# Combining the folded V halves on GpSimd ahead of the V spectra, and sharing the odd-correlation buffer with the exponentials buffer

A Trainium2 kernel in raw Bass, reviewed for correctness before it was run.

## The reference

~~~python
import numpy as np
import jax
import jax.numpy as jnp
def _softmax(x, axis=-1):
    return jax.nn.softmax(x, axis=axis)
def _gelu(x):
    return jax.nn.gelu(x, approximate=True)
def _silu(x):
    return jax.nn.silu(x)
def _sigmoid(x):
    return jax.nn.sigmoid(x)
def _layernorm(x, axis=-1, eps=1e-05):
    m = jnp.mean(x, axis=axis, keepdims=True)
    v = jnp.var(x, axis=axis, keepdims=True)
    return (x - m) / jnp.sqrt(v + eps)
def _scatter_add(tgt, idx, src, axis=0):
    return tgt.at[idx].add(src)
def _segment_sum(src, seg, n):
    return jax.ops.segment_sum(src, seg, n)
kernel_name = 'mk_flamingo_gated_d1_seqx_r2_bb7289'
def setup_inputs(seed: int=0):
    np.random.seed(seed)
    _w = jnp.asarray
    def _rec_inputs():
        import jax
        import jax.numpy as jnp
        _rk = jax.random.key(seed)
        x = -0.000125 + 0.9999 * jax.random.normal(jax.random.fold_in(_rk, 1), (8, 512, 2048), jnp.float32)
        _lenS = 512 - jax.random.randint(jax.random.fold_in(_rk, 7), (8,), 0, max(1, 512 // 4) + 1, jnp.int32)
        _lenS2 = 512 - jax.random.randint(jax.random.fold_in(_rk, 8), (8,), 0, max(1, 512 // 4) + 1, jnp.int32)
        _ctx_4096P = jax.random.normal(jax.random.fold_in(_rk, 11), (8, 16, 2048), jnp.float32)
        _ctx_4096c = jax.random.dirichlet(jax.random.fold_in(_rk, 511), 0.3 * jnp.ones((16,), jnp.float32), (8, 512))
        _ctx_4096t = jnp.einsum('bsk,bkd->bsd', _ctx_4096c, _ctx_4096P)
        _ctx_4096t = _ctx_4096t * jax.lax.rsqrt(jnp.mean(jnp.square(_ctx_4096t)) + 1e-12) * 0.953939
        ctx_4096 = -1.52775e-05 + 0.999936 * (_ctx_4096t + 0.3 * jax.random.normal(jax.random.fold_in(_rk, 611), (8, 512, 2048), jnp.float32))
        _g = jax.random.normal(jax.random.fold_in(_rk, 9001), (2, 1), jnp.float32)
        _g = jnp.sign(_g) * jnp.maximum(jnp.abs(_g), 1.0) + (_g == 0) * 1.0
        g_xattn = _g[0]
        g_ffn = _g[1]
        return (x, ctx_4096, g_xattn, g_ffn)
    x, ctx_4096, g_xattn, g_ffn = _rec_inputs()
    def _L0_xattn_setup():
        import jax, jax.numpy as jnp
        import numpy as np
        H = 8
        C = 2
        def _autocorrelation(Q, K, V):
            B, L, D = Q.shape
            d = D // H
            q = Q.reshape(B, L, H, d).transpose(0, 2, 1, 3)
            k = K.reshape(B, L, H, d).transpose(0, 2, 1, 3)
            v = V.reshape(B, L, H, d).transpose(0, 2, 1, 3)
            qf = jnp.fft.fft(q, axis=2)
            kf = jnp.fft.fft(k, axis=2)
            corr = jnp.fft.ifft(qf * jnp.conj(kf), axis=2).real
            topk = int(C * np.log(L))
            w, idx = jax.lax.top_k(corr.transpose(0, 1, 3, 2), topk)
            w = jax.nn.softmax(w, axis=-1)
            pos = jnp.arange(L)[:, None]
            out = jnp.zeros_like(v)
            for i in range(topk):
                g = jnp.minimum(idx[:, :, None, :, i] + pos, L - 1)
                out = out + w[:, :, None, :, i] * jnp.take_along_axis(v, g, axis=2)
            return out.transpose(0, 2, 1, 3).reshape(B, L, D)
        key = jax.random.key(seed)
        k1, k2, k3 = jax.random.split(key, 3)
        B, L, D = (16, 256, 2048)
        Q = jax.random.normal(k1, (B, L, D), dtype=jnp.float32)
        K = jax.random.normal(k2, (B, L, D), dtype=jnp.float32)
        V = jax.random.normal(k3, (B, L, D), dtype=jnp.float32)
        return {'Q': Q, 'K': K, 'V': V}
    _L0_xattn_all = _L0_xattn_setup()
    _L0_xattn_in = {k: v for k, v in _L0_xattn_all.items() if k in ()}
    del _L0_xattn_all
    def _L0_ffn_setup():
        import jax, jax.numpy as jnp
        import numpy as np
        B, S, D, O, E, R = (4, 1024, 2048, 2048, 8, 16)
        SCALING = 32.0 / 16.0
        MAX_THRESHOLD = 0.125
        key = jax.random.key(seed)
        ks = jax.random.split(key, 8)
        return {'x': jax.random.normal(ks[0], (B, S, D), jnp.float32), 'W_base': jax.random.normal(ks[1], (O, D), jnp.float32) * (1.0 / np.sqrt(D)), 'b_base': jax.random.normal(ks[2], (O,), jnp.float32) * 0.02, 'W_gate': jax.random.normal(ks[3], (E, D), jnp.float32) * (1.0 / np.sqrt(D)), 'W_thr': jax.random.normal(ks[4], (D,), jnp.float32) * (1.0 / np.sqrt(D)), 'b_thr': jax.random.normal(ks[5], (1,), jnp.float32) * 0.02, 'A_w': jax.random.normal(ks[6], (E, R, D), jnp.float32) * (1.0 / np.sqrt(D)), 'B_w': jax.random.normal(ks[7], (E, O, R), jnp.float32) * (1.0 / np.sqrt(R))}
    _L0_ffn_all = _L0_ffn_setup()
    _L0_ffn_in = {k: v for k, v in _L0_ffn_all.items() if k in ('W_base', 'b_base', 'W_gate', 'W_thr', 'b_thr', 'A_w', 'B_w')}
    del _L0_ffn_all
    return {'x': x, 'ctx_4096': ctx_4096, 'g_xattn': g_xattn, 'g_ffn': g_ffn, 'L0_ffn_W_base': _L0_ffn_in['W_base'], 'L0_ffn_b_base': _L0_ffn_in['b_base'], 'L0_ffn_W_gate': _L0_ffn_in['W_gate'], 'L0_ffn_W_thr': _L0_ffn_in['W_thr'], 'L0_ffn_b_thr': _L0_ffn_in['b_thr'], 'L0_ffn_A_w': _L0_ffn_in['A_w'], 'L0_ffn_B_w': _L0_ffn_in['B_w']}
def reference(x, ctx_4096, g_xattn, g_ffn, L0_ffn_W_base, L0_ffn_b_base, L0_ffn_W_gate, L0_ffn_W_thr, L0_ffn_b_thr, L0_ffn_A_w, L0_ffn_B_w):
    import jax
    import jax.numpy as jnp
    def _L0_xattn_ref(Q, K, V):
        import jax, jax.numpy as jnp
        import numpy as np
        H = 8
        C = 2
        def _autocorrelation(Q, K, V):
            B, L, D = Q.shape
            d = D // H
            q = Q.reshape(B, L, H, d).transpose(0, 2, 1, 3)
            k = K.reshape(B, L, H, d).transpose(0, 2, 1, 3)
            v = V.reshape(B, L, H, d).transpose(0, 2, 1, 3)
            qf = jnp.fft.fft(q, axis=2)
            kf = jnp.fft.fft(k, axis=2)
            corr = jnp.fft.ifft(qf * jnp.conj(kf), axis=2).real
            topk = int(C * np.log(L))
            w, idx = jax.lax.top_k(corr.transpose(0, 1, 3, 2), topk)
            w = jax.nn.softmax(w, axis=-1)
            pos = jnp.arange(L)[:, None]
            out = jnp.zeros_like(v)
            for i in range(topk):
                g = jnp.minimum(idx[:, :, None, :, i] + pos, L - 1)
                out = out + w[:, :, None, :, i] * jnp.take_along_axis(v, g, axis=2)
            return out.transpose(0, 2, 1, 3).reshape(B, L, D)
        return _autocorrelation(Q, K, V)
    def _L0_ffn_ref(x, W_base, b_base, W_gate, W_thr, b_thr, A_w, B_w):
        import jax, jax.numpy as jnp
        import numpy as np
        B, S, D, O, E, R = (4, 1024, 2048, 2048, 8, 16)
        SCALING = 32.0 / 16.0
        MAX_THRESHOLD = 0.125
        base = jnp.einsum('bsd,od->bso', x, W_base) + b_base
        xf = x.reshape(-1, D)
        gate = jax.nn.softmax(xf @ W_gate.T, axis=-1)
        thr = jax.nn.sigmoid(xf @ W_thr + b_thr[0]) * MAX_THRESHOLD
        adapted = gate - thr[:, None]
        selected = (adapted >= 0).astype(x.dtype)
        w = adapted * selected
        wsum = jnp.sum(w, axis=-1, keepdims=True)
        wsum = jnp.where(wsum == 0, jnp.ones_like(wsum), wsum)
        w = w / wsum
        h = jnp.einsum('nd,erd->ner', xf, A_w)
        moe = jnp.einsum('ner,ne,eor->no', h, w, B_w) * SCALING
        return base + moe.reshape(base.shape)
    x = x + jnp.tanh(g_xattn[0]) * _L0_xattn_ref(_layernorm(x, axis=-1), ctx_4096, ctx_4096)
    x = x + jnp.tanh(g_ffn[0]) * _L0_ffn_ref(_layernorm(x, axis=-1), L0_ffn_W_base, L0_ffn_b_base, L0_ffn_W_gate, L0_ffn_W_thr, L0_ffn_b_thr, L0_ffn_A_w, L0_ffn_B_w)
    return x
_drawn_inputs = setup_inputs
def setup_inputs(seed=0):
    import zlib
    import numpy as np
    out = dict(_drawn_inputs(seed))
    spreads = {}
    factors = {'L0_ffn_b_base': 5.933}
    for name, (base, spread) in spreads.items():
        noise = np.random.default_rng([zlib.crc32(name.encode()), seed]).standard_normal(out[name].shape)
        drawn = base * np.exp(spread * noise) if base else spread * noise
        out[name] = jnp.asarray(drawn.astype(out[name].dtype))
    for name, factor in factors.items():
        out[name] = (out[name] * factor).astype(out[name].dtype)
    return out
~~~

## The kernel before

This version passed the check below.

Parts that the change does not touch are left out, as marked.

~~~python
import concourse.bass as bass
from concourse import mybir
from contextlib import ExitStack
import numpy as np
B, L, D = 8, 512, 2048
C = 512
HALF = L // 2
NCH = D // C
STEPS = B * NCH
CT = C // 128
TT = L // 128
TOPK = int(2 * np.log(L))
EPS = 1e-5
ROWS = B * L // 128
E, R = 8, 16
KD = D // 128
NG = E * R + E + 1
SCALING = 2.0
MAX_THRESHOLD = 0.125
N_SCALE, W_SCALE = 16.0, 64.0
ER, OR, EI, OI = range(4)
Q_COLS, W_COLS, V_COLS, P_COLS, O_COLS = 4 * 2 * 128, 4 * 2 * 128, 6 * 128, 4 * HALF, 4 * 128
Q_AT, W_AT = 0, Q_COLS
V_AT = W_AT + W_COLS
P_AT = V_AT + V_COLS
O_AT = P_AT + P_COLS
I_AT = O_AT + O_COLS
def dft_tables():
    g = np.arange(128)[None, :].astype(np.float64)
    even, odd, half = 2 * np.pi * 2 * g / L, 2 * np.pi * (2 * g + 1) / L, np.pi
    def forward(at):
        at = at[:, None]
        ei = -np.sin(even * at)
        return np.cos(even * at), np.cos(odd * at), ei, -np.sin(odd * at)
    t = np.arange(HALF).astype(np.float64)
    q = np.stack(forward(t - 127.5))
    q[EI, :, 0] = -np.sin(half * (t - 127.5))
    w = np.stack(forward(t))
    w[EI, :, 0] = np.cos(half * t)
    m = 112 - 16 * (np.arange(128) // 16) + np.arange(128) % 16 + 0.5
    v = np.stack(forward(m))
    v[EI, :, 0] = -np.sin(half * m)
    v = np.concatenate([v, -v[OR:OR + 1], -v[OI:OI + 1]])
    def by_block(a, rows):
        return a.reshape(a.shape[0], rows, 128, 128).transpose(2, 0, 1, 3).reshape(128, -1)
    p = np.stack([np.cos(even.T * t), np.cos(odd.T * t), -np.sin(even.T * t), -np.sin(odd.T * t)], axis=1) * 2 / L
    p[0, ER] /= 2
    p[0, EI] = np.cos(half * t) / L
    o = np.stack([np.cos(even.T * m), np.cos(odd.T * m), np.sin(even.T * m), np.sin(odd.T * m)], axis=1) * 2 / L
    o[0, ER] /= 2
    o[0, EI] = -np.sin(half * m) / L
    parts = [by_block(q, 2), by_block(w, 2), by_block(v, 1), p.reshape(128, -1), o.reshape(128, -1), np.eye(128)]
    return (np.concatenate(parts, axis=1).astype(np.float32),)
def newton(dve, step, done, sqrt_done, sqrt_n, var, std, tmp, mean, scale, bias, factor):
    ALU = mybir.AluOpType
# ... lines 56 to 61 left out
    dve.wait_ge(step, done + 3)
    dve.tensor_scalar(tmp[:, :], tmp[:, :], -0.5 * factor, 1.5 * factor, ALU.mult, ALU.add).then_inc(step, 1)
    dve.wait_ge(step, done + 4)
    dve.tensor_tensor(scale[:, :], scale[:, :], tmp[:, :], ALU.mult).then_inc(step, 1)
# ... lines 66 to 68 left out
def flamingo_kernel(nc, x, ctx_v, g_xattn, g_ffn, w_base, b_base, w_gate, w_thr, b_thr, a_w, b_w,
                    tables, out):
    f32, f16 = mybir.dt.float32, mybir.dt.float16
    ALU, ACT, AX = mybir.AluOpType, mybir.ActivationFunctionType, mybir.AxisListType
    ds = bass.ds
    x2 = nc.dram_tensor("x2_scratch", (B, L, D), f32, kind="Internal").ap()
# ... lines 75 to 84 left out
    with whole:
        def sem(name):
            return whole.enter_context(nc.semaphore(name))
        def keep(name, shape, dt=f32):
            return whole.enter_context(nc.sbuf_tensor(name, shape, dt))
# ... lines 90 to 92 left out
        gate_neg = keep("gate_neg", [128, 1])
        norm = keep("norm", [128, D])
        banks = whole.enter_context(nc.psum_tensor("bank", [128, 8, 512], f32))
        bank = [banks[:, n, :] for n in range(8)]
        b_loaded = sem("b_loaded")
        ident_loaded, gates_loaded, gates_ready = sem("ident_loaded"), sem("gates_loaded"), sem("gates_ready")
        with ExitStack() as s:
            def sb(name, shape, dt=f32):
                return s.enter_context(nc.sbuf_tensor(name, shape, dt))
            table = sb("table", [128, I_AT])
            q_tab = table[:, Q_AT:W_AT].rearrange("p (a j g) -> p a j g", a=4, j=2)
            w_tab = table[:, W_AT:V_AT].rearrange("p (a j g) -> p a j g", a=4, j=2)
            v_tab = table[:, V_AT:P_AT].rearrange("p (a g) -> p a g", a=6)
            p_tab = table[:, P_AT:O_AT].rearrange("p (a q) -> p a q", a=4)
            o_tab = table[:, O_AT:I_AT].rearrange("p (a q) -> p a q", a=4)
            xt = sb("xt", [128, TT, C])
            qf = sb("qf", [128, TT, C])
            vt = sb("vt", [128, 4, C])
            v_sym = sb("v_sym", [128, 4, C])
            v_last = sb("v_last", [128, 1, C])
            spec_v1 = sb("spec_v1", [128, 2, 5, C])
            spec_v = sb("spec_v", [128, 2, 5, C])
            prod_a = sb("prod_a", [128, 4, C])
            prod_b = sb("prod_b", [128, 4, C])
            odd_part = sb("odd_part", [128, CT, HALF])
            halves = sb("halves", [128, CT, C])
            corr = sb("corr", [128, CT, C])
            top = sb("top", [128, CT, 16])
            neg_max, w_sum, w_inv = sb("neg_max", [128, CT]), sb("w_sum", [128, CT]), sb("w_inv", [128, CT])
            wt = sb("wt", [128, TT, C])
            spec_o = sb("spec_o", [128, 2, 4, C])
            term = sb("term", [128, 4, 2, C])
            ei_scale = sb("ei_scale", [128, 1])
            xres = sb("xres", [128, 2, 2, 2, C])
            xstat = sb("xstat", [128, TT, C])
            x_stats = sb("x_stats", [128, TT, NCH, 6])
            mv, var, std, tmp = sb("mv", [128, TT, 2]), sb("var", [128, TT]), sb("std", [128, TT]), sb("tmp", [128, TT])
            ln1_scale, ln1_bias = sb("ln1_scale", [128, TT]), sb("ln1_bias", [128, TT])
            v_dc = sb("v_dc", [1, 2, 1, C])
            early = [prod_a[:, :, :], halves[:, :, :], corr[:, :, :], wt[:, :, :]]
            table_loaded = sem("table_loaded")
            ei_scale_set = sem("ei_scale_set")
            x_loaded, v_loaded, v_last_loaded = sem("x_loaded"), sem("v_loaded"), sem("v_last_loaded")
            res_loaded, x2_stored = [sem("res_loaded0"), sem("res_loaded1")], [sem("x2_stored0"), sem("x2_stored1")]
            dc_loaded = [sem("dc_loaded0"), sem("dc_loaded1")]
            early_loaded = [sem(f"early_loaded{n}") for n in range(NCH)]
            xstat_loaded, xstat_used = sem("xstat_loaded"), sem("xstat_used")
            ln1_var, ln1_sqrt, ln1_ready = sem("ln1_var"), sem("ln1_sqrt"), sem("ln1_ready")
            mv_made, ln1_step = sem("mv_made"), sem("ln1_step")
            x_normed, q_folded, v_symmed, v_shifted = sem("x_normed"), sem("q_folded"), sem("v_symmed"), sem("v_shifted")
            q_made, q_used, v_made, v_copied = sem("q_made"), sem("q_used"), sem("v_made"), sem("v_copied")
            prod_made, corr_made, odd_copied, corr_split = (sem("prod_made"), sem("corr_made"), sem("odd_copied"),
                                                            sem("corr_split"))
            max_step, top_ready, exp_made, w_made, w_scaled = (sem("max_step"), sem("top_ready"), sem("exp_made"),
                                                               sem("w_made"), sem("w_scaled"))
            w_turned, w_copied, wspec_made = sem("w_turned"), sem("w_copied"), sem("wspec_made")
            term_made, term_added, dc_added, out_made = (sem("term_made"), sem("term_added"), sem("dc_added"),
                                                         sem("out_made"))
            cos_added, sine_added = sem("cos_added"), sem("sine_added")
            block = s.enter_context(nc.Block())
            LOOP, TURN = (2, STEPS - 6), NCH
            def least(i):
                return i if isinstance(i, int) else LOOP[0]
            def most(i):
                return i if isinstance(i, int) else LOOP[1] - 1
            def steps(eng, step):
                for i in range(LOOP[0]):
                    step(i, i % 2, i % NCH)
                with eng.Fori(0, (LOOP[1] - LOOP[0]) // TURN) as m:
                    for u in range(LOOP[0], LOOP[0] + TURN):
                        step(TURN * m + u, u % 2, u % NCH)
                for i in range(LOOP[1], STEPS + 1):
                    step(i, i % 2, i % NCH)
            def X(par):
                return banks[:, 4 * par:4 * par + 4, :]
            def pair(four, n):
                return four[:, 2 * n:2 * n + 2, :]
            @block.sync
            def _(sp):
                def load_v(i):
                    if least(i) >= 1:
                        sp.wait_ge(v_symmed, 2 * i)
                    b, c = i // NCH, (i % NCH) * C
                    sp.nop(nofuse=True)
# ... lines 177 to 180 left out
                def load_v_last(i):
                    if least(i) >= 1:
                        sp.wait_ge(v_shifted, i)
                    b, c = i // NCH, (i % NCH) * C
                    sp.nop(nofuse=True)
# ... lines 186 to 225 left out
                load_v_last(0)
                sp.dma_start(table[:, :], tables[:, 0:I_AT]).then_inc(table_loaded, 16)
                for n in range(NCH):
                    sp.dma_start(early[n], x_t[0, :, :, n * C:(n + 1) * C]).then_inc(early_loaded[n], 16)
# ... lines 230 to 243 left out
                def step(i, par, phase):
# ... lines 245 to 252 left out
                    if i + 2 < STEPS:
                        load_x(i + 2)
                    if i + 3 < STEPS:
                        load_v(i + 3)
                    if i >= 1:
                        store(i - 1, 1 - par)
                for i in range(STEPS + 1):
                    step(i, i % 2, i % NCH)
                for par in range(2):
                    sp.wait_ge(x2_stored[par], 160 * (STEPS // 2))
            @block.tensor
            def _(pe):
                def v_spectra(n, four):
                    real, imag = pair(four, 0), pair(four, 1)
                    if least(n) >= 2:
                        pe.wait_ge(term_made, 12 * (n - 2) + 10)
                    pe.wait_ge(v_shifted, n + 1)
                    pe.matmul(real[:, 0, :], v_tab[:, ER, :], v_sym[:, 1, :], start=True, stop=True)
                    pe.matmul(real[:, 1, :], v_tab[:, OR, :], v_sym[:, 1, :], start=True, stop=True).then_inc(v_made, 1)
                    if least(n) >= 2:
                        pe.wait_ge(term_made, 12 * (n - 2) + 12)
                    pe.wait_ge(v_symmed, 2 * (n + 1))
                    pe.matmul(imag[:, 0, :], v_tab[:, EI, :], v_sym[:, 3, :], start=True, stop=True)
                    pe.matmul(imag[:, 1, :], v_tab[:, OI, :], v_sym[:, 3, :], start=True, stop=True).then_inc(v_made, 1)
                    pe.wait_ge(v_copied, 4 * n + 1)
                    pe.matmul(real[:, 0, :], v_tab[:, ER, :], v_sym[:, 0, :], start=True, stop=False)
                    pe.matmul(real[:, 0, :], v_tab[:, ER, :], v_sym[:, 1, :], start=False, stop=True)
                    pe.matmul(real[:, 1, :], v_tab[:, OR, :], v_sym[:, 0, :], start=True, stop=False)
                    pe.matmul(real[:, 1, :], v_tab[:, 4, :], v_sym[:, 1, :], start=False, stop=True).then_inc(v_made, 1)
                    pe.wait_ge(v_copied, 4 * n + 2)
                    pe.matmul(imag[:, 0, :], v_tab[:, EI, :], v_sym[:, 2, :], start=True, stop=False)
                    pe.matmul(imag[:, 0, :], v_tab[:, EI, :], v_sym[:, 3, :], start=False, stop=True)
                    pe.matmul(imag[:, 1, :], v_tab[:, OI, :], v_sym[:, 2, :], start=True, stop=False)
                    pe.matmul(imag[:, 1, :], v_tab[:, 5, :], v_sym[:, 3, :], start=False, stop=True).then_inc(v_made, 1)
                def q_spectra(i, four):
                    pe.wait_ge(q_folded, 2 * (i + 1))
                    for half in range(2):
                        pe.wait_ge(v_copied, 4 * i + 3 + half)
                        for row in range(2):
                            for j in range(2):
                                mm = pe.matmul(pair(four, half)[:, row, :], q_tab[:, 2 * half + row, j, :],
                                               qf[:, 2 * row + j, :], start=(j == 0), stop=(j == 1))
                        mm.then_inc(q_made, 1)
                def turn_w(c, four):
                    for y in range(2):
                        if least(c) >= 1:
                            pe.wait_ge(sine_added, 4 * (c - 1) + 2 * (y + 1))
                        for ct in range(CT):
                            if y == 0:
                                pe.wait_ge(w_scaled, 4 * c + ct + 1)
                            for k in range(2):
                                j = 2 * y + k
                                mm = pe.transpose(pair(four, y)[:, k, ct * 128:(ct + 1) * 128],
                                                  corr[:, ct, j * 128:(j + 1) * 128], ident[:, :])
                        mm.then_inc(w_turned, 1)
                def w_spectra(c, mine, other):
                    for y in range(2):
                        for half in range(2):
# ... lines 311 to 322 left out
                            mm.then_inc(wspec_made, 1)
                def correlate(i, four):
                    pe.wait_ge(prod_made, 2 * (i + 1))
                    for ct in range(CT):
# ... lines 327 to 334 left out
                    mm.then_inc(corr_made, 1)
                def out_tiles(c, four, h):
                    if most(c) + 1 < STEPS:
                        pe.wait_ge(corr_split, 2 * (c + 2))
                    pe.wait_ge(term_added, 8 * c + (4 if h == 1 else 8))
                    to = pair(four, 1 - h)
# ... lines 341 to 365 left out
            def _(act):
                def normalise(i):
                    act.wait_ge(x_loaded, 16 * (i + 1))
                    act.wait_ge(ln1_ready, i // NCH + 1)
                    for t in range(TT):
                        act.activation(xt[:, t, :], xt[:, t, :], ACT.Identity, bias=ln1_bias[:, t:t + 1],
                                       scale=ln1_scale[:, t:t + 1]).then_inc(x_normed, 1)
                def copy_v(n, par, four, whole_v):
                    real, imag = pair(four, 0), pair(four, 1)
                    spec = (spec_v if whole_v else spec_v1)[:, par]
                    first = 4 * n + 2 * whole_v
                    if not whole_v and least(n) >= 2:
                        act.wait_ge(term_made, 12 * (n - 1))
                    act.wait_ge(v_made, first + 1)
                    act.activation(spec[:, 0:2, :], real[:, 0:1, :].to_broadcast([128, 2, C]), ACT.Copy)
                    act.activation(spec[:, 2, :], real[:, 1, :], ACT.Copy).then_inc(v_copied, 1)
                    act.wait_ge(v_made, first + 2)
                    act.activation(spec[:, 3, :], imag[:, 0, :], ACT.Copy, scale=ei_scale[:, :])
                    act.activation(spec[:, 4, :], imag[:, 1, :], ACT.Copy)
                    act.wait_ge(v_copied, first + 1)
                    act.activation(spec[0:1, 0, :], imag[0:1, 0, :], ACT.Copy).then_inc(v_copied, 1)
                def copy_w(c, four):
                    if least(c) >= 1:
                        act.wait_ge(wspec_made, 4 * c)
                    for y in range(2):
                        act.wait_ge(w_turned, 2 * c + y + 1)
                        act.activation(wt[:, 2 * y:2 * y + 2, :], pair(four, y), ACT.Copy).then_inc(w_copied, 1)
                def copy_odd(i, four):
                    if least(i) >= 1:
                        act.wait_ge(corr_split, 2 * i)
                    act.wait_ge(corr_made, i + 1)
                    act.activation(odd_part[:, :, :], four[:, :, HALF:C], ACT.Copy).then_inc(odd_copied, 1)
                def exponentials(i):
                    act.wait_ge(top_ready, 1 + 4 * i)
                    for ct in range(CT):
                        act.activation(halves[:, ct, :], corr[:, ct, :], ACT.Exp, bias=neg_max[:, ct:ct + 1])\
                           .then_inc(exp_made, 1)
                def scale_w(i):
                    act.wait_ge(top_ready, 4 * (i + 1))
                    for ct in range(CT):
                        act.activation(corr[:, ct, :], corr[:, ct, :], ACT.Copy, scale=w_inv[:, ct:ct + 1])\
                           .then_inc(w_scaled, 1)
                def deviation(b):
                    act.wait_ge(ln1_var, b + 1)
                    act.activation(std[:, :], var[:, :], ACT.Sqrt).then_inc(ln1_sqrt, 1)
                act.wait_ge(ei_scale_set, 2)
                copy_v(0, 0, X(0), False)
                copy_v(0, 0, X(0), True)
                deviation(0)
                normalise(0)
                act.wait_ge(gates_loaded, 32)
                act.activation(gates[:, :], gates_raw[:, :], ACT.Tanh).then_inc(gates_ready, 1)
                act.wait_ge(gates_ready, 1)
                act.activation(gate_neg[:, :], gates[:, 0:1], ACT.Copy, scale=-1.0).then_inc(gates_ready, 1)
                act.wait_ge(gates_ready, 2)
                def step(i, par, phase):
# ... lines 422 to 440 left out
            def _(dve):
                def shift_v(n):
                    dve.wait_ge(v_last_loaded, 16 * (n + 1))
                    dve.wait_ge(v_symmed, 2 * n + 1)
                    dve.scalar_tensor_tensor(out=v_sym[:, 0:2, :], in0=v_last[:, :, :].to_broadcast([128, 2, C]), scalar=-2.0,
                                             in1=v_sym[:, 0:2, :], op0=ALU.mult, op1=ALU.add).then_inc(v_shifted, 1)
                def q_times_k(i, par, four):
                    k = spec_v[:, par]
                    real, imag = pair(four, 0), pair(four, 1)
# ... lines 450 to 453 left out
                    dve.tensor_tensor(prod_a[:, 0:2, :], real, k[:, 1:3, :], ALU.mult)
                    dve.tensor_tensor(prod_b[:, 2:4, :], real, k[:, 3:5, :], ALU.mult).then_inc(q_used, 1)
                    dve.wait_ge(q_made, 2 * i + 2)
                    dve.tensor_tensor(prod_b[:, 0:2, :], imag, k[:, 3:5, :], ALU.mult)
                    dve.tensor_tensor(prod_a[:, 2:4, :], imag, k[:, 0:3:2, :], ALU.mult).then_inc(q_used, 1)
                def w_times_v(c, par, mine, other, y):
                    v, v1 = spec_v[:, par], spec_v1[:, par]
                    o0r, o0i, o1r, o1i = spec_o[:, 0, 0:2, :], spec_o[:, 0, 2:4, :], spec_o[:, 1, 0:2, :], spec_o[:, 1, 2:4, :]
                    if y == 0:
# ... lines 463 to 466 left out
                        dve.wait_ge(wspec_made, 4 * c + 1)
                        dve.tensor_tensor(o0r, real, v[:, 1:3, :], ALU.mult).then_inc(term_made, 1)
                        dve.tensor_tensor(term[:, 0], real, v[:, 3:5, :], ALU.mult).then_inc(term_made, 1)
                        dve.tensor_tensor(o1r, real, v1[:, 1:3, :], ALU.mult).then_inc(term_made, 1)
                        dve.tensor_tensor(term[:, 1], real, v1[:, 3:5, :], ALU.mult).then_inc(term_made, 1)
                        dve.wait_ge(dc_loaded[par], 16 * (c // 2 + 1))
                        dve.wait_ge(term_made, 12 * c + 3)
                        dve.scalar_tensor_tensor(out=spec_o[0:1, :, 0, :], in0=v_dc[:, par, :, :].to_broadcast([1, 2, C]), scalar=float(L),
                                                 in1=spec_o[0:1, :, 0, :], op0=ALU.mult, op1=ALU.add).then_inc(dc_added, 1)
                        dve.wait_ge(wspec_made, 4 * c + 2)
                        dve.tensor_tensor(term[:, 2], imag, v[:, 3:5, :], ALU.mult).then_inc(term_made, 1)
                        dve.tensor_tensor(o0i, imag, v[:, 0:3:2, :], ALU.mult).then_inc(term_made, 1)
                        dve.tensor_tensor(term[:, 3], imag, v1[:, 3:5, :], ALU.mult).then_inc(term_made, 1)
                        dve.tensor_tensor(o1i, imag, v1[:, 0:3:2, :], ALU.mult).then_inc(term_made, 1)
                    else:
                        real, imag = pair(other, 0), pair(other, 1)
                        dve.wait_ge(wspec_made, 4 * c + 3)
                        dve.wait_ge(term_added, 8 * c + 1)
                        dve.tensor_tensor(term[:, 2], real, v1[:, 1:3, :], ALU.mult).then_inc(term_made, 1)
                        dve.wait_ge(term_added, 8 * c + 2)
                        dve.tensor_tensor(term[:, 0], real, v1[:, 3:5, :], ALU.mult).then_inc(term_made, 1)
                        dve.wait_ge(wspec_made, 4 * c + 4)
                        dve.wait_ge(term_added, 8 * c + 3)
                        dve.tensor_tensor(term[:, 3], imag, v1[:, 3:5, :], ALU.mult).then_inc(term_made, 1)
                        dve.wait_ge(term_added, 8 * c + 4)
                        dve.tensor_tensor(term[:, 1], imag, v1[:, 0:3:2, :], ALU.mult).then_inc(term_made, 1)
                def largest(i, four):
                    if least(i) >= 1:
                        dve.wait_ge(w_turned, 2 * i)
                    dve.wait_ge(odd_copied, i + 1)
                    e = four[:, :, 0:HALF]
                    dve.tensor_tensor(corr[:, :, 0:HALF], e, odd_part[:, :, :], ALU.add).then_inc(corr_split, 1)
                    dve.tensor_tensor(corr[:, :, HALF:C], e, odd_part[:, :, :], ALU.subtract).then_inc(corr_split, 1)
                    base = 12 * i
                    dve.wait_ge(corr_split, 2 * (i + 1))
                    for ct in range(CT):
                        if ct == 0:
                            dve.nop(nofuse=True)
                        dve.max(top[:, ct, 0:8], corr[:, ct, :]).then_inc(max_step, 1)
                    dve.wait_ge(max_step, base + 4)
                    dve.tensor_scalar(neg_max[:, :], top[:, :, 0], -1.0, None, ALU.mult).then_inc(top_ready, 1)
                    for ct in range(CT):
                        dve.match_replace(prod_a[:, ct, :], top[:, ct, 0:8], corr[:, ct, :], -3.0e38)\
                           .then_inc(max_step, 1)
                    for ct in range(CT):
                        dve.wait_ge(max_step, base + 4 + ct + 1)
                        dve.nop(nofuse=True)
                        dve.max(top[:, ct, 8:16], prod_a[:, ct, :]).then_inc(max_step, 1)
                def select(i):
                    for ct in range(CT):
                        dve.wait_ge(max_step, 12 * i + 8 + ct + 1)
                        dve.wait_ge(exp_made, 4 * i + ct + 1)
                        dve.scalar_tensor_tensor(out=corr[:, ct, :], in0=corr[:, ct, :], scalar=top[:, ct, TOPK - 1:TOPK],
                                                 in1=halves[:, ct, :], op0=ALU.is_ge, op1=ALU.mult,
                                                 accum_out=w_sum[:, ct:ct + 1]).then_inc(w_made, 1)
                    dve.wait_ge(w_made, 4 * (i + 1))
                    dve.reciprocal(w_inv[:, :], w_sum[:, :]).then_inc(top_ready, 3)
                def residual(c, par, four):
                    dve.wait_ge(res_loaded[par], 160 * (c // 2 + 1))
                    for h in (1, 0):
# ... lines 527 to 530 left out
                    for n, h in enumerate((1, 0)):
                        dve.wait_ge(cos_added, 2 * c + n + 1)
                        for at, gate in enumerate((gates[:, 0:1], gate_neg[:, :])):
                            dve.scalar_tensor_tensor(out=xres[:, par, h, at, :], in0=pair(four, 1 - h)[:, 1, :], scalar=gate,
                                                     in1=xres[:, par, h, at, :], op0=ALU.mult, op1=ALU.add).then_inc(sine_added, 1)
                def take_stats(n, chunk, early_from=None):
                    if early_from is not None:
# ... lines 538 to 544 left out
                def variance(b):
# ... lines 546 to 550 left out
                    dve.wait_ge(mv_made, b + 1)
                    dve.tensor_scalar(var[:, :], mv[:, :, 1], EPS, None, ALU.add).then_inc(ln1_var, 1)
                def scales(b):
                    newton(dve, ln1_step, 6 * b, ln1_sqrt, b + 1, var, std, tmp, mv[:, :, 0], ln1_scale, ln1_bias, 1.0)
                    dve.wait_ge(ln1_step, 6 * (b + 1))
                    dve.tensor_copy(tmp[:, :], ln1_bias[:, :]).then_inc(ln1_ready, 1)
                def step(i, par, phase):
# ... lines 558 to 569 left out
                    if least(i) >= 1:
                        w_times_v(i - 1, 1 - par, mine, other, 1)
                    if most(i) < STEPS:
                        largest(i, mine)
                        select(i)
# ... lines 575 to 583 left out
                scales(0)
                dve.wait_ge(gates_ready, 2)
                take_stats(NCH, 0)
                steps(dve, step)
            @block.gpsimd
            def _(pool):
                def fold_v(n):
                    pool.wait_ge(v_loaded, 160 * (n + 1))
                    if least(n) >= 1:
                        pool.wait_ge(v_made, 4 * n)
                    pool.tensor_tensor(v_sym[:, 0:2, :], vt[:, 0:2, :], vt[:, 2:4, :], ALU.add).then_inc(v_symmed, 1)
                    pool.tensor_tensor(v_sym[:, 2:4, :], vt[:, 0:2, :], vt[:, 2:4, :], ALU.subtract).then_inc(v_symmed, 1)
                def fold_q(i):
                    if least(i) >= 1:
                        pool.wait_ge(q_made, 2 * i)
                    pool.wait_ge(x_normed, 4 * (i + 1))
                    pool.tensor_tensor(qf[:, 0:2, :], xt[:, 0:2, :], xt[:, 2:4, :], ALU.add).then_inc(q_folded, 1)
                    pool.tensor_tensor(qf[:, 2:4, :], xt[:, 0:2, :], xt[:, 2:4, :], ALU.subtract).then_inc(q_folded, 1)
                def sum_qk(i):
                    pool.wait_ge(q_used, 2 * (i + 1))
                    pool.tensor_tensor(prod_a[:, 0:2, :], prod_a[:, 0:2, :], prod_b[:, 0:2, :], ALU.add)\
                        .then_inc(prod_made, 1)
                    pool.tensor_tensor(prod_a[:, 2:4, :], prod_a[:, 2:4, :], prod_b[:, 2:4, :], ALU.subtract)\
                        .then_inc(prod_made, 1)
                def sum_wv(c):
                    o0r, o0i, o1r, o1i = spec_o[:, 0, 0:2, :], spec_o[:, 0, 2:4, :], spec_o[:, 1, 0:2, :], spec_o[:, 1, 2:4, :]
                    todo = [(o0r, ALU.add, 2, 5, 0), (o0i, ALU.subtract, 0, 6, 0), (o1r, ALU.add, 3, 7, 0),
                            (o1i, ALU.subtract, 1, 8, 0), (o0r, ALU.add, 2, 9, 1), (o0i, ALU.subtract, 0, 10, 2),
                            (o0r, ALU.add, 3, 11, 5), (o0i, ALU.add, 1, 12, 6)]
                    pool.wait_ge(dc_added, c + 1)
                    for to, sign, buffer, made, own in todo:
                        pool.wait_ge(term_made, 12 * c + made)
                        if own:
                            pool.wait_ge(term_added, 8 * c + own)
                        pool.tensor_tensor(to, to, term[:, buffer], sign).then_inc(term_added, 1)
                pool.memset(ei_scale[:, :], 1.0).then_inc(ei_scale_set, 1)
                pool.wait_ge(ei_scale_set, 1)
                pool.memset(ei_scale[0:1, :], 0.0).then_inc(ei_scale_set, 1)
                fold_v(0)
                fold_q(0)
                fold_v(1)
                def step(i, par, phase):
                    if most(i) < STEPS:
                        sum_qk(i)
                    if least(i) >= 1:
                        sum_wv(i - 1)
                    if most(i) + 1 < STEPS:
                        fold_q(i + 1)
                    if most(i) + 2 < STEPS:
                        fold_v(i + 2)
                steps(pool, step)
        with ExitStack() as s:
            def sb(name, shape, dt=f32):
                return s.enter_context(nc.sbuf_tensor(name, shape, dt))
            w_hi, w_lo = sb("w_hi", [128, KD, D], f16), sb("w_lo", [128, KD, D], f16)
            ag_hi, ag_lo = sb("ag_hi", [128, KD, NG], f16), sb("ag_lo", [128, KD, NG], f16)
            b_hi, b_lo = sb("b_hi", [128, D], f16), sb("b_lo", [128, D], f16)
# ... lines 641 to 658 left out
            NW = D // 128
            JOBS = NW + 3
            EARLY = 4
            DESCALE = 1.0 / (N_SCALE * W_SCALE)
# ... lines 663 to 688 left out
            FLOOP = (2, ROWS - 2)
# ... lines 690 to 701 left out
            with nc.Block() as block:
# ... lines 703 to 818 left out
                def _(act):
# ... lines 820 to 832 left out
                    def turned_hi(i):
                        if fleast(i) >= 1:
                            act.wait_ge(base_made, i)
                        for q in range(4):
                            act.wait_ge(turned, 4 * i + q + 1)
                            act.activation(nt_hi[:, 4 * q:4 * q + 4, :].rearrange("p k t -> p (k t)"),
                                           turn_bank[q % 2][:, :], ACT.Copy).then_inc(nt_hi_made, 1)
                    def gating(i):
                        act.wait_ge(logits_made, i + 1)
# ... lines 842 to 851 left out
                    def hw_hi(i):
                        if fleast(i) >= 1:
                            act.wait_ge(dense_made, 4 * i)
                        act.wait_ge(hw_turned, i + 1)
                        act.activation(hwt_hi[:, :], hw_bank[:, 0:128], ACT.Copy).then_inc(hwt_hi_made, 1)
                    def step(i, par):
                        gating(i)
# ... lines 859 to 869 left out
                def _(dve):
                    def weights_lo(first, last):
                        for g in range(first, last):
                            dve.wait_ge(wt_hi, g + 1)
                            dve.scalar_tensor_tensor(out=weight_target(g // 4, g % 4, 1), in0=weight_bank(g // 4, g % 4),
                                                     scalar=W_SCALE, in1=weight_target(g // 4, g % 4, 0), op0=ALU.mult,
                                                     op1=ALU.subtract).then_inc(wt_lo, 1)
                    def statistics(i, x2):
                        for q in range(NCH):
# ... lines 879 to 883 left out
                        dve.wait_ge(ln2_step, LN2_OPS * i + 2)
                        dve.tensor_scalar(var[:, :], mv[:, 1:2], EPS, None, ALU.add).then_inc(ln2_step, 1)
                        if fleast(i) >= 1:
                            dve.wait_ge(normed, i)
                        newton(dve, ln2_step, LN2_OPS * i + 3, ln2_sqrt, i + 1, var, std, tmp, mv[:, 0:1],
                               ln2_scale, ln2_bias, N_SCALE)
                    def turned_lo(i, first, last):
                        if first == 0 and fleast(i) >= 1:
                            dve.wait_ge(base_made, i)
                        for q in range(first, last):
                            dve.wait_ge(nt_hi_made, 4 * i + q + 1)
                            dve.tensor_tensor(nt_lo[:, 4 * q:4 * q + 4, :].rearrange("p k t -> p (k t)"),
                                              turn_bank[q % 2][:, :],
                                              nt_hi[:, 4 * q:4 * q + 4, :].rearrange("p k t -> p (k t)"),
                                              ALU.subtract).then_inc(nt_lo_made, 1)
                    def gating(i):
                        done = [0]
# ... lines 901 to 923 left out
                    def hw_lo(i):
                        if fleast(i) >= 1:
                            dve.wait_ge(dense_made, 4 * i)
                        dve.wait_ge(hwt_hi_made, i + 1)
                        dve.tensor_tensor(hwt_lo[:, :], hw_bank[:, 0:128], hwt_hi[:, :], ALU.subtract).then_inc(hwt_lo_made, 1)
                    def finish(i, par):
                        dve.wait_ge(bias_added, i + 1)
                        for o in range(4):
                            cols = slice(o * 512, (o + 1) * 512)
                            dve.wait_ge(dense_made, 4 * i + o + 1)
                            dve.scalar_tensor_tensor(out=row[:, par, cols], in0=dense[o][:, :], scalar=out_gate[:, :],
                                                     in1=row[:, par, cols], op0=ALU.mult, op1=ALU.add).then_inc(out_ready, 1)
                    def step(i, par):
                        gating(i)
# ... lines 938 to 957 left out
                @block.gpsimd
                def _(pool):
                    def step(i, par):
                        if fmost(i) == 0:
                            pool.wait_ge(x2_loaded[0], 16)
                        pool.wait_ge(normed, i + 1)
                        pool.tensor_tensor(row[:, par, :], row[:, par, :], bias[:, :], ALU.add).then_inc(bias_added, 1)
                    pool.wait_ge(bias_ready, 3)
                    tiles(pool, step)
_INS = ['x', 'ctx_4096', 'g_xattn', 'g_ffn', 'L0_ffn_W_base', 'L0_ffn_b_base', 'L0_ffn_W_gate', 'L0_ffn_W_thr',
        'L0_ffn_b_thr', 'L0_ffn_A_w', 'L0_ffn_B_w']
def kernel(**inputs):
# ... lines 970 to 973 left out
    for name, a in [(n, inputs[n]) for n in _INS] + list(zip(("tables",), dft_tables())):
        a = np.ascontiguousarray(a)
        arrays[f"in_{name}_dram"] = a
        args.append(nc.dram_tensor(f"in_{name}_dram", a.shape, mybir.dt.from_np(a.dtype), kind="ExternalInput").ap())
    out = nc.dram_tensor("out_0_dram", (B, L, D), mybir.dt.float32, kind="ExternalOutput").ap()
# ... lines 979 to 982 left out
~~~

## The change

The second phase of `v_spectra` used two accumulating matmuls per spectrum row, with negated copies of the OR and OI tables. The change forms the sum and the difference of the folded halves once on GpSimd, in a new `join_v`, so each row needs one matmul and the negated tables go away. To pay for the new `v_odd` buffer, `odd_part` becomes a view of the first half of `halves`, which is idle while the odd correlation is live.

~~~diff
--- before.py
+++ after.py
@@ -18,9 +18,9 @@
 SCALING = 2.0
 MAX_THRESHOLD = 0.125
 N_SCALE, W_SCALE = 16.0, 64.0
 ER, OR, EI, OI = range(4)
-Q_COLS, W_COLS, V_COLS, P_COLS, O_COLS = 4 * 2 * 128, 4 * 2 * 128, 6 * 128, 4 * HALF, 4 * 128
+Q_COLS, W_COLS, V_COLS, P_COLS, O_COLS = 4 * 2 * 128, 4 * 2 * 128, 4 * 128, 4 * HALF, 4 * 128
 Q_AT, W_AT = 0, Q_COLS
 V_AT = W_AT + W_COLS
 P_AT = V_AT + V_COLS
 O_AT = P_AT + P_COLS
@@ -39,9 +39,8 @@
     w[EI, :, 0] = np.cos(half * t)
     m = 112 - 16 * (np.arange(128) // 16) + np.arange(128) % 16 + 0.5
     v = np.stack(forward(m))
     v[EI, :, 0] = -np.sin(half * m)
-    v = np.concatenate([v, -v[OR:OR + 1], -v[OI:OI + 1]])
     def by_block(a, rows):
         return a.reshape(a.shape[0], rows, 128, 128).transpose(2, 0, 1, 3).reshape(128, -1)
     p = np.stack([np.cos(even.T * t), np.cos(odd.T * t), -np.sin(even.T * t), -np.sin(odd.T * t)], axis=1) * 2 / L
     p[0, ER] /= 2
@@ -101,22 +100,23 @@
                 return s.enter_context(nc.sbuf_tensor(name, shape, dt))
             table = sb("table", [128, I_AT])
             q_tab = table[:, Q_AT:W_AT].rearrange("p (a j g) -> p a j g", a=4, j=2)
             w_tab = table[:, W_AT:V_AT].rearrange("p (a j g) -> p a j g", a=4, j=2)
-            v_tab = table[:, V_AT:P_AT].rearrange("p (a g) -> p a g", a=6)
+            v_tab = table[:, V_AT:P_AT].rearrange("p (a g) -> p a g", a=4)
             p_tab = table[:, P_AT:O_AT].rearrange("p (a q) -> p a q", a=4)
             o_tab = table[:, O_AT:I_AT].rearrange("p (a q) -> p a q", a=4)
             xt = sb("xt", [128, TT, C])
             qf = sb("qf", [128, TT, C])
             vt = sb("vt", [128, 4, C])
             v_sym = sb("v_sym", [128, 4, C])
+            v_odd = sb("v_odd", [128, 2, C])
             v_last = sb("v_last", [128, 1, C])
             spec_v1 = sb("spec_v1", [128, 2, 5, C])
             spec_v = sb("spec_v", [128, 2, 5, C])
             prod_a = sb("prod_a", [128, 4, C])
             prod_b = sb("prod_b", [128, 4, C])
-            odd_part = sb("odd_part", [128, CT, HALF])
             halves = sb("halves", [128, CT, C])
+            odd_part = halves[:, :, 0:HALF]
             corr = sb("corr", [128, CT, C])
             top = sb("top", [128, CT, 16])
             neg_max, w_sum, w_inv = sb("neg_max", [128, CT]), sb("w_sum", [128, CT]), sb("w_inv", [128, CT])
             wt = sb("wt", [128, TT, C])
@@ -139,8 +139,9 @@
             xstat_loaded, xstat_used = sem("xstat_loaded"), sem("xstat_used")
             ln1_var, ln1_sqrt, ln1_ready = sem("ln1_var"), sem("ln1_sqrt"), sem("ln1_ready")
             mv_made, ln1_step = sem("mv_made"), sem("ln1_step")
             x_normed, q_folded, v_symmed, v_shifted = sem("x_normed"), sem("q_folded"), sem("v_symmed"), sem("v_shifted")
+            v_joined = sem("v_joined")
             q_made, q_used, v_made, v_copied = sem("q_made"), sem("q_used"), sem("v_made"), sem("v_copied")
             prod_made, corr_made, odd_copied, corr_split = (sem("prod_made"), sem("corr_made"), sem("odd_copied"),
                                                             sem("corr_split"))
             max_step, top_ready, exp_made, w_made, w_scaled = (sem("max_step"), sem("top_ready"), sem("exp_made"),
@@ -274,17 +275,14 @@
                     pe.wait_ge(v_symmed, 2 * (n + 1))
                     pe.matmul(imag[:, 0, :], v_tab[:, EI, :], v_sym[:, 3, :], start=True, stop=True)
                     pe.matmul(imag[:, 1, :], v_tab[:, OI, :], v_sym[:, 3, :], start=True, stop=True).then_inc(v_made, 1)
                     pe.wait_ge(v_copied, 4 * n + 1)
-                    pe.matmul(real[:, 0, :], v_tab[:, ER, :], v_sym[:, 0, :], start=True, stop=False)
-                    pe.matmul(real[:, 0, :], v_tab[:, ER, :], v_sym[:, 1, :], start=False, stop=True)
-                    pe.matmul(real[:, 1, :], v_tab[:, OR, :], v_sym[:, 0, :], start=True, stop=False)
-                    pe.matmul(real[:, 1, :], v_tab[:, 4, :], v_sym[:, 1, :], start=False, stop=True).then_inc(v_made, 1)
+                    pe.wait_ge(v_joined, 2 * (n + 1))
+                    pe.matmul(real[:, 0, :], v_tab[:, ER, :], v_sym[:, 0, :], start=True, stop=True)
+                    pe.matmul(real[:, 1, :], v_tab[:, OR, :], v_odd[:, 0, :], start=True, stop=True).then_inc(v_made, 1)
                     pe.wait_ge(v_copied, 4 * n + 2)
-                    pe.matmul(imag[:, 0, :], v_tab[:, EI, :], v_sym[:, 2, :], start=True, stop=False)
-                    pe.matmul(imag[:, 0, :], v_tab[:, EI, :], v_sym[:, 3, :], start=False, stop=True)
-                    pe.matmul(imag[:, 1, :], v_tab[:, OI, :], v_sym[:, 2, :], start=True, stop=False)
-                    pe.matmul(imag[:, 1, :], v_tab[:, 5, :], v_sym[:, 3, :], start=False, stop=True).then_inc(v_made, 1)
+                    pe.matmul(imag[:, 0, :], v_tab[:, EI, :], v_sym[:, 2, :], start=True, stop=True)
+                    pe.matmul(imag[:, 1, :], v_tab[:, OI, :], v_odd[:, 1, :], start=True, stop=True).then_inc(v_made, 1)
                 def q_spectra(i, four):
                     pe.wait_ge(q_folded, 2 * (i + 1))
                     for half in range(2):
                         pe.wait_ge(v_copied, 4 * i + 3 + half)
@@ -393,9 +391,9 @@
                 def copy_odd(i, four):
                     if least(i) >= 1:
                         act.wait_ge(corr_split, 2 * i)
                     act.wait_ge(corr_made, i + 1)
-                    act.activation(odd_part[:, :, :], four[:, :, HALF:C], ACT.Copy).then_inc(odd_copied, 1)
+                    act.activation(odd_part, four[:, :, HALF:C], ACT.Copy).then_inc(odd_copied, 1)
                 def exponentials(i):
                     act.wait_ge(top_ready, 1 + 4 * i)
                     for ct in range(CT):
                         act.activation(halves[:, ct, :], corr[:, ct, :], ACT.Exp, bias=neg_max[:, ct:ct + 1])\
@@ -494,10 +492,10 @@
                     if least(i) >= 1:
                         dve.wait_ge(w_turned, 2 * i)
                     dve.wait_ge(odd_copied, i + 1)
                     e = four[:, :, 0:HALF]
-                    dve.tensor_tensor(corr[:, :, 0:HALF], e, odd_part[:, :, :], ALU.add).then_inc(corr_split, 1)
-                    dve.tensor_tensor(corr[:, :, HALF:C], e, odd_part[:, :, :], ALU.subtract).then_inc(corr_split, 1)
+                    dve.tensor_tensor(corr[:, :, 0:HALF], e, odd_part, ALU.add).then_inc(corr_split, 1)
+                    dve.tensor_tensor(corr[:, :, HALF:C], e, odd_part, ALU.subtract).then_inc(corr_split, 1)
                     base = 12 * i
                     dve.wait_ge(corr_split, 2 * (i + 1))
                     for ct in range(CT):
                         if ct == 0:
@@ -592,8 +590,14 @@
                     if least(n) >= 1:
                         pool.wait_ge(v_made, 4 * n)
                     pool.tensor_tensor(v_sym[:, 0:2, :], vt[:, 0:2, :], vt[:, 2:4, :], ALU.add).then_inc(v_symmed, 1)
                     pool.tensor_tensor(v_sym[:, 2:4, :], vt[:, 0:2, :], vt[:, 2:4, :], ALU.subtract).then_inc(v_symmed, 1)
+                def join_v(n):
+                    pool.wait_ge(v_shifted, n + 1)
+                    pool.wait_ge(v_symmed, 2 * (n + 1))
+                    pool.tensor_tensor(v_odd[:, :, :], v_sym[:, 0:4:2, :], v_sym[:, 1:4:2, :], ALU.subtract).then_inc(v_joined, 1)
+                    pool.wait_ge(v_joined, 2 * n + 1)
+                    pool.tensor_tensor(v_sym[:, 0:4:2, :], v_sym[:, 0:4:2, :], v_sym[:, 1:4:2, :], ALU.add).then_inc(v_joined, 1)
                 def fold_q(i):
                     if least(i) >= 1:
                         pool.wait_ge(q_made, 2 * i)
                     pool.wait_ge(x_normed, 4 * (i + 1))
@@ -619,13 +623,16 @@
                 pool.memset(ei_scale[:, :], 1.0).then_inc(ei_scale_set, 1)
                 pool.wait_ge(ei_scale_set, 1)
                 pool.memset(ei_scale[0:1, :], 0.0).then_inc(ei_scale_set, 1)
                 fold_v(0)
+                join_v(0)
                 fold_q(0)
                 fold_v(1)
                 def step(i, par, phase):
                     if most(i) < STEPS:
                         sum_qk(i)
+                    if most(i) + 1 < STEPS:
+                        join_v(i + 1)
                     if least(i) >= 1:
                         sum_wv(i - 1)
                     if most(i) + 1 < STEPS:
                         fold_q(i + 1)
~~~

## The check

The check is the build for the chip, then a run in the instruction-level simulator with its race detector on. The run must end, and the outputs must be finite and agree with the reference within bounds. The ways it can end:

A. it passes
B. a data race: two accesses to the same memory (SBUF, PSUM or DRAM) that nothing orders, a PSUM bank conflict among them
C. a semaphore race: a wait that different increments can meet, or an increment or clear that is not ordered with a wait and can change what the wait sees
D. deadlock or hang: instructions wait on each other for ever, whether the build finds the cycle, the simulator stops, or the run times out
E. NaN or inf turns up in an output or on the way
F. wrong values: finite, but they differ from the reference by more than the check allows
G. a read of memory that was never written or still holds another tile's data, or an access out of bounds
H. the build refuses the kernel: no space, an operand or instruction that the hardware rules do not allow, or a check of the builder such as low-precision accumulation
I. the chip stops the program with an error

## The review, before the run

**Algebra and layout.** The old real row 1 was OR·v0 + (−OR)·v1, which equals OR·(v0−v1) = OR·`v_odd[:, 0]`. Imag row 1 likewise uses v2−v3 = `v_odd[:, 1]`. The even rows use v0+v1 and v2+v3, written in place. `0:4:2` selects rows 0 and 2, and `1:4:2` selects rows 1 and 3. The existing `k[:, 0:3:2, :]`, paired with two-row operands, shows that stepped slices round up. `V_COLS`, `a=4` and the shortened `v` agree (4·128 columns), and later offsets derive from them. Only fp32 rounding order changes.

**Space.** `v_odd` costs 4 KiB per partition, the old `odd_part` returns 4 KiB, and the table shrinks by 1 KiB.

**`v_sym` rows 0 and 2.** The first join waits `v_shifted, n + 1` (DVE done) and `v_symmed, 2 * (n + 1)` (both folds landed). The second join overwrites its sources only after `v_joined, 2 * n + 1`. Early PE matmuls may overlap it, but they read rows 1 and 3 only. This is disjoint by bytes, though a detector using bounding ranges would complain. Late matmuls wait `v_joined, 2 * (n + 1)`. `fold_v(n+1)` waits `v_made, 4 * (n + 1)`, which follows the last reads and transitively the join.

**`v_odd` reuse.** `join_v(n)` follows `fold_v(n)` on GpSimd, and that waits `v_made, 4 * n`. PE has then read the previous `v_odd`.

**Counts.** `v_joined` gains 2 per n. `join_v(0)` plus n = 1..31 from steps 0..30 makes 32 calls, matching 32 `v_spectra` calls and reaching 64. Only GpSimd increments it, and the second increment follows a wait on the first. The loop covers i = 2..25, so the `most(i) + 1 < STEPS` guard is uniform there.

**`odd_part` over `halves`.**
- `exponentials(i)` against the odd reads in `largest(i)`: it waits `top_ready, 1 + 4 * i`, which DVE raises after its own `corr_split, 2 * (i + 1)` wait. Both reads are done.
- `copy_odd(i)` against `select(i-1)` reading `halves`: the visible `corr_split, 2 * i` wait is not enough alone. However, `corr_made, i + 1` comes after `w_spectra(i-1)`, which shares the `mine` banks and is consumed before `largest`. That needs `copy_w`, `turn_w` and `scale_w(i-1)`, and `scale_w` waits `top_ready, 4 * i`, raised by the reciprocal after all four selects. The order is transitive.
- The early DMA into `halves` is consumed by the initial statistics, before `q_times_k(0)` and hence before `corr_made` = 1.

**PSUM.** Each matmul is now a single start/stop group in its own bank. The overwrite still waits `v_copied` 4n+1 or 4n+2.

**Deadlock: the least trusted place.** GpSimd now runs `join_v(i+1)` before `sum_wv(i-1)`, while DVE's `w_times_v(i-1, …, 1)` waits `term_added, 8 * c + 1` from that sum. If DVE called `shift_v(i+1)` after this second half, the two would block each other at i = 1.

The call is in omitted lines, so its position must be inferred. `fold_v(1)` follows `fold_q(0)`, which needs `scales(0)`, and nothing after `scales(0)` shifts V before `steps`. So `shift_v(1)` belongs to step 0 and `shift_v(i+1)` to step i. `v_spectra(i+1)` waits at the fine counts `12 * (n - 2) + 10` and `+ 12`, so it is meant to start as that second half drains. That favours a shift in the omitted block ahead of it.

With that order the chain closes. `fold_v(i+1)` ended GpSimd step i−1, and the first half needs `w_spectra(i-1)`, older sums and the `dc_loaded` load. `sum_qk(i)` needs `q_spectra(i)`, which precedes `v_spectra(i+1)` on PE. In the prologue, `join_v(0)` needs `shift_v(0)`, which ACT's order already forces before `scales(0)`.

**GpSimd self-dependence.** The Trainium skill's "GPSIMD Engine Reference" warns that consecutive Pool instructions do not synchronise the cores. Here each core reads only its own partitions, and explicit waits stand between the dependent operations.

Chances: A 0.83, B 0.05, C 0.01, D 0.07, E 0.005, F 0.015, G 0.005, H 0.01, I 0.005.

Forecast: A

## The result

The version passed the check. It also gave the right result on a Trainium2 chip.

## An earlier try

An earlier version of this change failed with a data race:

~~~text
RaceCondition: Single-core race (core 0)
READ(v_sym) without proper synchronization with prior op WRITE(v_sym) which is Pool instruction #9, but this READ is only synchronized with Pool instructions through #8.
Prior Instruction I-5099 :  PL TensorTensor out=[dt.float32@v_sym_set+1024:[[2048, 128], [1, 1024]]] in=[dt.float32@vt_set:[[2048, 128], [1, 1024]], dt.float32@vt_set+1024:[[2048, 128], [1, 1024]]] op=AluOpType.subtract  update:S[v_symmed]++1
Current Instruction I-1592 :  PE Matmult out=[dt.float32@bank_set+1024:[[4096, 128], [1, 512]]] in=[dt.float32@v_sym_set+1536:[[2048, 128], [1, 512]], dt.float32@table_set+2304:[[4096, 128], [1, 128]]] start_tensor_calc=True stop_tensor_calc=True tile_size=(128, 128) tile_position=(0, 0) 
~~~

From that version to this one:

~~~diff
--- before.py
+++ after.py
@@ -266,18 +266,19 @@
                 def v_spectra(n, four):
                     real, imag = pair(four, 0), pair(four, 1)
                     if least(n) >= 2:
                         pe.wait_ge(term_made, 12 * (n - 2) + 10)
                     pe.wait_ge(v_shifted, n + 1)
                     pe.matmul(real[:, 0, :], v_tab[:, ER, :], v_sym[:, 1, :], start=True, stop=True)
                     pe.matmul(real[:, 1, :], v_tab[:, OR, :], v_sym[:, 1, :], start=True, stop=True).then_inc(v_made, 1)
                     if least(n) >= 2:
                         pe.wait_ge(term_made, 12 * (n - 2) + 12)
+                    pe.wait_ge(v_symmed, 2 * (n + 1))
                     pe.matmul(imag[:, 0, :], v_tab[:, EI, :], v_sym[:, 3, :], start=True, stop=True)
                     pe.matmul(imag[:, 1, :], v_tab[:, OI, :], v_sym[:, 3, :], start=True, stop=True).then_inc(v_made, 1)
                     pe.wait_ge(v_copied, 4 * n + 1)
                     pe.wait_ge(v_joined, 2 * (n + 1))
                     pe.matmul(real[:, 0, :], v_tab[:, ER, :], v_sym[:, 0, :], start=True, stop=True)
                     pe.matmul(real[:, 1, :], v_tab[:, OR, :], v_odd[:, 0, :], start=True, stop=True).then_inc(v_made, 1)
                     pe.wait_ge(v_copied, 4 * n + 2)
                     pe.matmul(imag[:, 0, :], v_tab[:, EI, :], v_sym[:, 2, :], start=True, stop=True)
                     pe.matmul(imag[:, 1, :], v_tab[:, OI, :], v_odd[:, 1, :], start=True, stop=True).then_inc(v_made, 1)
~~~

## Which parts matter

Each of these was run through the same check:

- the change without its part at lines 278 to 397 (from `pe.matmul(real[:, 0, :], v_tab[:, ER, :], v_sym[:, 0, :], start=True, `) of the kernel before: was refused by the build ("IndexError: index 4 for dimension 1 is out of range [0, 4) for [128, 4, 128]. Note bass does not support negative indexing. /   line 989, in kernel: flamingo_kernel(nc, *args, out) /   line 264, in flamingo_kernel: @block.tensor")

## Why

The change adds a GpSimd producer, `join_v`, between the folds and the late matmuls of `v_spectra`. It also turns `odd_part` into a view of `halves`.

**Early imag matmuls against the second fold.** This is the place the earlier try settles. `fold_v` writes `v_sym` rows 0 and 1 first, then rows 2 and 3. `shift_v` waits for `v_symmed` no further than `2 * n + 1`, so PE's wait on `v_shifted, n + 1` covers the first fold and not the second.

The early imag matmuls read `v_sym[:, 3, :]`. In the report, `v_sym_set+1536` is row 3, and the prior write `v_sym_set+1024` is the subtract over rows 2 and 3, Pool instruction #9, with PE synchronised through #8. The later `pe.wait_ge(v_joined, 2 * (n + 1))` stands after these matmuls and cannot help them. The only line that differs in the passing version is `pe.wait_ge(v_symmed, 2 * (n + 1))`, which the kernel before also had.

**In-place sum against the early reads.** The second join rewrites rows 0 and 2, while the early matmuls read rows 1 and 3. No shown wait puts the early reads before that write. The detector accepted the strided write, which fits rows that share no bytes. Writing the sum into rows 1 and 3 instead would have hit those reads (not run).

**Late matmuls.** They read `v_odd` and rows 0 and 2. Only GpSimd raises `v_joined`, twice per `n`. The second join waits `v_joined, 2 * n + 1`, so the difference has read rows 0 and 2 before they change. PE waits for 2(n+1). A wait for 2n+1 would have left the row-0 read unordered with the second join (not run). For reuse, `join_v(n)` follows `fold_v(n)` on GpSimd, and that waits `v_made, 4 * n`, after PE's last reads for n−1.

**Place of the join on GpSimd.** In the prologue the order is `fold_v(0)`, `join_v(0)`, `fold_q(0)`, `fold_v(1)`.
- `fold_q(0)` waits `x_normed`, which comes from `normalise(0)`.
- On ACT, `normalise(0)` stands after `copy_v(0, 0, X(0), True)`, which waits for `v_made` 3.
- The third increment comes from the late real matmul, behind `v_joined` 2.

With `join_v(0)` after `fold_q(0)`, GpSimd would wait on work that needs the join standing later in its own code: a hang (not run). In `step`, `join_v(i + 1)` stands before `fold_v(i + 2)`, which waits `v_made, 4 * (i + 2)`, a count that the late matmuls of `v_spectra(i + 1)` complete, and those need that join. Swapping the two would hang too (not run).

**`halves` shared with `odd_part`.** `exponentials(i)` waits `top_ready, 1 + 4 * i`. DVE raises it after `dve.wait_ge(corr_split, 2 * (i + 1))`, so both reads of the odd half are complete. In the other direction, `copy_odd(i)` waits `corr_split, 2 * i`, which does not cover `select(i-1)` reading `halves`. `scale_w(i-1)` on ACT does: it waits `top_ready, 4 * i`, raised by the reciprocal after four selects. Its place relative to `copy_odd(i)` is in lines left out, so the exact route is not shown; the pass shows only that no race was reported.

**Table and matmuls go together.** With the four-row table but the old matmuls, the build refused index 4. That run stops before any ordering could be tested, so it says nothing of the buffer sharing or the joins.

**Numbers.** OR·v0 + (−OR)·v1 equals OR·(v0−v1), and each late matmul is one start/stop group. Only rounding moves, and the outputs stayed within bounds.

The exact place of `shift_v(i+1)` on DVE is in lines left out. That the run ended means it stands ahead of `w_times_v(i - 1, 1 - par, mine, other, 1)`: that call waits for `sum_wv(i - 1)`, which stands after `join_v(i + 1)` on GpSimd, and the join waits for the shift.

## On a chip

The Trainium skill's "PSUM — Partial Sum Buffer" says two engines meeting in one bank and quadrant raise an error on the chip, and this change shortens PE's work in those banks. The version also gave the right result on a Trainium2 chip, as the result reports; that nothing can go wrong under other timings rests on the waits in the code.

## The review in hindsight

The forecast was right. The step that decided it was tracing `join_v` on both sides: its waits on `v_shifted` and `v_symmed`, PE's wait on `v_joined, 2 * (n + 1)`, and the 32 calls reaching 64. The `halves` paragraph was also sound in noticing that "the visible `corr_split, 2 * i` wait is not enough alone".

There is one real gap. Of the early matmuls the review says "they read rows 1 and 3 only" and weighs them only against the join. It never checks row 3 against the second fold. The line that orders it, `pe.wait_ge(v_symmed, 2 * (n + 1))`, is context in the diff, and its absence is exactly what failed in the earlier try. `shift_v` waiting for `v_symmed` no further than `2 * n + 1` shows that `v_shifted` could not stand in for it.

The prologue was argued through `scales(0)`. The visible `fold_q(0)` to `copy_v` chain gives a direct reason why `join_v(0)` must stand where it does.

## What to carry to other kernels

When a new producer and semaphore are put in front of some readers of a buffer, list every reader and check that each stands after a wait that covers the bytes it reads. A new wait placed later does not replace an older one that earlier instructions rely on. Follow a semaphore back to what its raiser itself waited for: here `v_shifted` vouched for the first fold and not the second. When a table loses rows, change every index into it in the same edit, as the refused build shows.
